# A change to a kernel

A Trainium2 kernel in raw Bass. Each change is traced through the code before it is run; then its result is given, and at the end why.

## The inputs

The reference program's inputs, by name, type and shape:

~~~text
L0_attn_x: float32 [2, 1024, 128]
L0_attn_w_q: float32 [128, 128]
L0_attn_b_q: float32 [128]
L0_attn_w_k: float32 [128, 128]
L0_attn_b_k: float32 [128]
L0_attn_w_v: float32 [128, 128]
L0_attn_b_v: float32 [128]
L0_attn_w_out: float32 [128, 128]
L0_attn_b_out: float32 [128]
L0_ffn_Wr: float32 [48, 128]
L0_ffn_W1: float32 [48, 4, 128, 128]
L0_ffn_b1: float32 [48, 4, 128]
L0_ffn_W2: float32 [48, 4, 128, 32]
L0_ffn_b2: float32 [48, 4, 32]
L1_attn_Wq: float32 [128, 128]
L1_attn_bq: float32 [128]
L1_attn_Wkd: float32 [128, 64]
L1_attn_bkd: float32 [64]
L1_attn_Wku: float32 [32, 256]
L1_attn_bku: float32 [256]
L1_attn_Wo: float32 [128, 128]
L1_attn_bo: float32 [128]
L1_ffn_centroids: float32 [8, 128]
L1_ffn_ln_g: float32 [8, 128]
L1_ffn_ln_b: float32 [8, 128]
L1_ffn_w1: float32 [8, 128, 512]
L1_ffn_b1: float32 [8, 512]
L1_ffn_w2: float32 [8, 512, 128]
L1_ffn_b2: float32 [8, 128]
~~~

## The kernel

This version passes the check below. Parts that the changes do not touch are left out, as marked.

~~~python
import concourse.bass as bass
from concourse import mybir
from contextlib import ExitStack
def build(nc, a, out):
    fp32 = mybir.dt.float32
    bf16 = mybir.dt.bfloat16
    u32 = mybir.dt.uint32
    ALU = mybir.AluOpType
    ACT = mybir.ActivationFunctionType
    AX = mybir.AxisListType
    x_dram, wr_dram = a["L0_attn_x"], a["L0_ffn_Wr"]
    B, S, D = x_dram.shape
    P = 128
    T = B * S
    NT = T // P
    BT = S // P
# ... lines 17 to 24 left out
    H1, DH = 16, 8
    SC1 = float(DH) ** -0.5
# ... lines 27 to 29 left out
    GH = 4
    NG = B * H1 // GH
    KQ = 72
    KM = KQ + 3
    NSORT = NT + E1 - 1
    NEG = -1.0e30
    STEPS = []
    for qc in range(S // 512):
# ... lines 38 to 40 left out
    NSTEP = len(STEPS)
    UNITS = []
    for u in range(8):
        UNITS += [(u // 2, 1, 4 + 2 * (u % 2)), (u // 2, 1, 5 + 2 * (u % 2)), (2 * (u // 4), 2, u % 4)]
# ... lines 45 to 51 stand in the diff
    def gathered(n):
        m = sum(1 if STEPS[i % NSTEP][2] == STEPS[i % NSTEP][1] * P else 2 for i in range(OUT0 + 1, n))
        return min(NT, m)
    def units_before(n):
        return min(NG * NU, NU + 2 + 3 * n, AHEAD + 2 * n)
    ctx = ExitStack()
    with ctx:
# ... lines 59 to 65 left out
        NACC = 4
        acc_rows = nc.dram_tensor("acc_rows", [NACC * T, D], fp32, kind="Internal").ap()
        q_scr = nc.dram_tensor("q_scr", [B, 3, NG // B, DH, GH * S], bf16, kind="Internal").ap()
        k_scr = nc.dram_tensor("k_scr", [B, 3, NG // B, DH, GH * S], bf16, kind="Internal").ap()
        m_scr = nc.dram_tensor("m_scr", [NG, 3 * GH * BT, P], bf16, kind="Internal").ap()
        xs_rows = nc.dram_tensor("xs_rows", [NSORT * P, D], fp32, kind="Internal").ap()
        ys_rows = nc.dram_tensor("ys_rows", [NSORT * P, D], fp32, kind="Internal").ap()
# ... lines 73 to 76 left out
        qk_mem = sb("qk_mem", [P, 2, T])
        qT, kT = qk_mem[:, 0, :], qk_mem[:, 1, :]
# ... lines 79 to 94 left out
        logits = mem1[:, 0:S]
# ... lines 96 to 111 left out
        probs = mem1[:, S:3 * S].rearrange("p (a s) -> p a s", a=2)
        probsT = mem1[:, 3 * S:5 * S].rearrange("p (a s) -> p a s", a=2)
# ... lines 114 to 124 left out
        b2p = mem1[0:2, S:S + NP * D].rearrange("p (n d) -> p n d", d=D)
        xg = mem1[:, 5 * S:5 * S + NP * D].rearrange("p (n d) -> p n d", d=D)
# ... lines 127 to 132 left out
        accs = w1r_flat[:, 0:NACC * T].rearrange("p (a t d) -> p a t d", a=NACC, d=D)
        identb = sb("identb", [P, P], bf16)
        causal = sb("causal", [P, P], bf16)
        before = sb("before", [P, P], bf16)
# ... lines 137 to 156 left out
        latT = w1r_flat[0:2 * LAT, NACC * T:NACC * T + T]
        parts_mem = w2s_flat.bitcast(bf16)
        parts = [parts_mem[:, 3 * T * i:3 * T * i + 3 * T].rearrange("p (a t) -> p a t", a=3) for i in range(2)]
        stack_mem = w1r_flat.bitcast(bf16)
        SM = GH * S
        def stack(side, g):
            o = (2 * (g % 3) + side) * SM
            return stack_mem[:, o:o + SM].rearrange("p (j t) -> p j t", j=GH)
        pr1 = qk_mem[:, :, :].rearrange("p a t -> p (a t)").rearrange("p (r j t) -> p r j t", r=2, j=GH)
        v_ext = xnT[:, :].rearrange("p (a t j c) -> p a t j c", a=2, t=BT, j=GH)
# ... lines 167 to 175 left out
        negm = sb("negm", [P, GH, BT])
        negr = sb("negr", [P, GH, BT])
        mparts = sb("mparts", [P, 3, GH, BT], bf16)
        mrows = sb("mrows", [3 * GH * BT, P], bf16)
        rden = sb("rden", [P, 4, GH])
# ... lines 181 to 186 left out
        tile_c = hb[:, 0, 0:NSORT * E1].rearrange("p (j e) -> p j e", e=E1)
# ... lines 188 to 193 left out
        iota_j = sb("iota_j", [P, NSORT])
        tile_f = sb("tile_f", [P, NSORT])
        tile_e = sb("tile_e", [P, NSORT], mybir.dt.int32)
# ... lines 197 to 199 left out
        pS = pb("pS", [P, 2, S])
        pT = pb("pT", [P, 2, 512])
        pM = pb("pM", [P, 512])
        pH = pb("pH", [P, 512])
        names = ("s_const s_xrows s_zero s_ones "
                 "s_st s_mv s_ve s_sd s_rstd s_xn s_wload s_wrload s_bload s_b1load s_b2load s_w2load "
                 "s_wtr s_wt s_xtr s_xt s_vo0 s_vo0e s_lg s_lgc s_pj s_pje_a s_pje_v "
                 "s_S s_max s_nm s_exp s_tr s_ev s_pv s_ri s_fin "
                 "s_t1 s_t2 s_t3 s_tf s_hb s_sl s_we s_wn s_ctr s_cc s_so "
                 "s_k1 s_w1load s_b1load1 s_cload s_wall s_xs0 s_silu s_x1 s_af s_rt s_oh s_rk s_rkc "
                 "s_q1 s_q1e s_la s_lae s_kk s_kke s_vv s_v1e s_cp s_sub s_scr "
                 "s_u s_um s_msp s_mt s_mte s_mrow s_s1 s_e1 s_sel s_pv1 s_ace s_tr1 s_rd1 s_nrm s_ve_b "
                 "s_pos s_te s_wj s_fa s_fae s_fb s_fbe s_relu s_fc s_fce s_al s_als s_gate "
                 "s_fin2 s_perm s_btr s_bte s_mscr s_ot s_ote s_pj1 s_fin1 s_vz s_vo s_smw s_lnb "
                 "s_xgt s_xge s_h s_hr s_ht s_hbias s_gelu s_y s_ysc s_accz s_sum s_out").split()
        sm = {n: sem(n) for n in names}
        s_x = [sem(f"s_xin{c}") for c in range(4)]
        s_g = [sem(f"s_gat{i}") for i in range(4)]
        s_w1 = [sem(f"s_w1_{i}") for i in range(RING)]
        s_sc = [sem(f"s_sc{i}") for i in range(2)]
        s_stk = [sem(f"s_stk{i}") for i in range(3)]
        s_ysd = [sem(f"s_ysd{i}") for i in range(2)]
# ... lines 222 to 226 left out
        acc_t = acc_rows.rearrange("(a t p) d -> p a t d", p=P, a=NACC)
        w1_v = a["L0_ffn_W1"].rearrange("e s d m -> d (e s) m")
        w2_v = a["L0_ffn_W2"].rearrange("e s m k -> m (e s) k")
        def ffn_part(n):
            m = n - FFN0
            return (m // 3, m % 3) if 0 <= m < 3 * NSORT else (-1, -1)
        def sel_count(n):
            return sum(1 for m in range(n + 1) if STEPS[m % NSTEP][2] == STEPS[m % NSTEP][1] * P)
        def ends(n):
            if n < 0 or n >= NG * NSTEP:
                return -1
            qc, kt = STEPS[n % NSTEP][:2]
            return 2 * (n // NSTEP) + qc if kt == 4 * qc + 3 else -1
        def ffn_count(n):
            return min(max(n - FFN0, 0), 3 * NSORT)
        def wait_ffn(eng, m):
            j, sub = (m - 1) // 3, (m - 1) % 3
            eng.wait_ge(sm[("s_fae", "s_fbe", "s_fce")[sub]], j + 1)
        def stack_ready(eng, g):
            eng.wait_ge(s_stk[g % 3], 16 * 18 * (g // 3 + 1))
        @block.sync
        def _(sp):
            for c in range(4):
                sp.dma_start(x_sb[:, 4 * c:4 * c + 4, :], x_t[:, 4 * c:4 * c + 4, :]).then_inc(s_x[c], 16)
            for j in range(4):
                w = a[("L0_attn_w_q", "L0_attn_w_k", "L0_attn_w_v", "L0_attn_w_out")[j]]
                sp.dma_start(w_in[:, j, :], w).then_inc(sm["s_wload"], 16)
# ... lines 254 to 283 left out
            sp.dma_start(xs_t[:, NT:NSORT, :], zer[:, 0:NSORT - NT, :]).then_inc(sm["s_xs0"], 16)
            for j in range(NACC):
                sp.dma_start(acc_t[:, j, :, :], zeros[:, :, :]).then_inc(sm["s_accz"], 16)
# ... lines 287 to 300 left out
            for p in range(RING, NP):
                sp.wait_ge(sm["s_h"], p - RING + 1)
# ... lines 303 to 305 left out
            sp.wait_ge(sm["s_h"], NP)
            for c in range(4):
                for j in range(NACC):
                    sp.dma_start(accs[:, j, 4 * c:4 * c + 4, :], acc_t[:, j, 4 * c:4 * c + 4, :]).then_inc(s_x[c], 16)
# ... lines 310 to 315 left out
            def load_stack(g):
                b, g4 = g // (NG // B), g % (NG // B)
                sp.wait_ge(sm["s_scr"], 16 * 6 * (b + 1))
                if g < 3:
                    sp.wait_ge(sm["s_vo"], g + 1)
                if g == 2:
                    sp.wait_ge(sm["s_vv"], NC)
                if g >= 3:
                    sp.wait_ge(sm["s_s1"], GH * NSTEP * (g - 2))
                for x in range(3):
                    for y in range(3):
                        r = 24 * x + 8 * y
                        for side in range(2):
                            src = (q_scr[b, x, g4], k_scr[b, y, g4])[side]
                            sp.dma_start(stack(side, g)[r:r + DH, :, :].rearrange("p j t -> p (j t)"),
                                         src).then_inc(s_stk[g % 3], 16)
            def store_parts(b):
                for st in range(3):
                    for side in range(2):
                        if st < 2:
                            sp.wait_ge(sm["s_cp"], 4 * b + 2 * st + side + 1)
                        else:
                            sp.wait_ge(sm["s_sub"], 4 * b + 2 + side + 1)
                        sp.dma_start((q_scr, k_scr)[side][b, st].rearrange("g d (j t) -> (g d j) t", j=GH),
                                     parts[side][:, st, b * S:b * S + S]).then_inc(sm["s_scr"], 16)
            def store_m(g):
                sp.wait_ge(sm["s_mte"], g + 1)
                sp.dma_start(m_scr[g], mrows[:, :]).then_inc(sm["s_mscr"], 16)
                sp.wait_ge(sm["s_mscr"], 16 * (g + 1))
                sp.dma_start(stack(0, g)[KQ:KM, :, :].rearrange("p j t -> p (j t)"),
# ... lines 346 to 355 left out
            for n in range(NG * NSTEP + 2):
                g = (n + 4) // NSTEP
                if (n + 4) % NSTEP == 0 and g < NG:
                    store_m(g)
                if n % NSTEP == 0 and n // NSTEP + 2 < NG and n:
                    load_stack(n // NSTEP + 2)
                j, sub = ffn_part(n)
                if sub == 0 and j + 3 < NSORT:
# ... lines 364 to 366 left out
                if sub == 2:
                    sp.wait_ge(sm["s_fce"], j + 1)
                    sp.dma_start(ys_rows[j * P:j * P + P, :], ys_sb[:, j % 2, :]).then_inc(s_ysd[j % 2], 16)
            for c in range(4):
                sp.wait_ge(sm["s_fin2"], 2 * c + 2)
                sp.dma_start(out_t[:, 4 * c:4 * c + 4, :], x_sb[:, 4 * c:4 * c + 4, :]).then_inc(sm["s_out"], 16)
            for i in range(2):
                sp.wait_ge(s_ysd[i], 16 * ((NSORT + 1 - i) // 2))
# ... lines 375 to 377 left out
            sp.wait_ge(sm["s_accz"], 16 * NACC)
            sp.wait_ge(sm["s_out"], 64)
        @block.gpsimd
        def _(pool):
# ... lines 382 to 391 left out
            pool.iota(iota_j[:, :], [[1, NSORT]], base=0, channel_multiplier=0, allow_small_or_imprecise_dtypes=True).then_inc(sm["s_k1"], 1)
# ... lines 393 to 415 left out
            pool.wait_ge(sm["s_accz"], 16 * NACC)
            for p in range(NP):
                if p + 6 < NP:
                    gather(p + 6)
                pool.wait_ge(sm["s_ysc"], p + 1)
                if p >= 2:
                    pool.wait_ge(s_sc[p % 2], 16 * (p // 2))
                pool.indirect_dma_start(out=acc_rows,
                                        out_offset=bass.IndirectOffsetOnAxis(ap=s_idx[:, p:p + 1], axis=0),
                                        in_=y_sb[:, p % 4, :], in_offset=None,
                                        compute_op=ALU.add).then_inc(s_sc[p % 2], 16)
            def build_v(g):
                if g >= 2:
                    pool.wait_ge(sm["s_pv1"], NSTEP * (g - 1))
                b, g4 = g // (NG // B), g % (NG // B)
                src = v_sb[:, b * BT:b * BT + BT, g4 * GH * DH:(g4 + 1) * GH * DH].rearrange("p t (j d) -> p t j d", d=DH)
                pool.tensor_copy(v_ext[:, g % 2, :, :, 0:DH], src).then_inc(sm["s_ve_b"], 1)
            pool.wait_ge(sm["s_x1"], 8)
            for g in range(3):
                pool.memset(stack(1, g)[64:KM, :, :], 1.0).then_inc(sm["s_vo"], 1)
            pool.wait_ge(sm["s_v1e"], NC)
            pool.wait_ge(sm["s_vv"], NC)
            pool.wait_ge(sm["s_vo"], 3)
            pool.memset(xnT[:, :], 0.0).then_inc(sm["s_vz"], 1)
            pool.wait_ge(sm["s_vz"], 1)
            pool.memset(v_ext[:, :, :, :, DH:DH + 1], 1.0).then_inc(sm["s_vz"], 1)
# ... lines 442 to 451 left out
            for n in range(NG * NSTEP + 2):
                if n < NG * NSTEP:
                    qc, kt, q0, cols = STEPS[n % NSTEP]
                    if q0 == kt * P:
                        pool.wait_ge(sm["s_e1"], GH * n + GH)
                        blk_ = pr1[:, n % 2, :, 0:P]
                        pool.affine_select(out=blk_, in_=blk_, compare_op=ALU.is_ge, fill=0.0, base=0,
                                           pattern=[[0, GH], [1, P]], channel_multiplier=-1).then_inc(sm["s_sel"], 1)
                for t in range(2 * n + 2, 2 * n + 4) if 2 * n + 2 < NT else ():
                    sort_tile(t)
                if n % NSTEP == NSTEP - 3 and 2 <= n // NSTEP + 1 < NG:
                    build_v(n // NSTEP + 1)
                if n == OUT0 + 1:
                    for i in range(2):
                        pool.wait_ge(s_ysd[i], 16 * ((NSORT + 1 - i) // 2))
# ... lines 467 to 470 left out
        def _(pe):
# ... lines 472 to 529 left out
            def scores(i):
# ... lines 531 to 537 left out
                for h in range(2):
                    last = nc.tensor.matmul(pS[:, i % 2, h * 512:h * 512 + 512], qT[:, i * P:i * P + P],
                                            kT[:, b * S + h * 512:b * S + h * 512 + 512], start=True, stop=True)
# ... lines 541 to 577 left out
            def spread(p):
                pe.wait_ge(s_g[p % 4], 16 * (p // 4 + 1))
                if p >= 2:
                    pe.wait_ge(sm["s_xge"], p - 1)
                nc.tensor.transpose(pT[:, p % 2, 0:P], xg[:, p, :], ident[:, :]).then_inc(sm["s_xgt"], 1)
            def up(p):
                pe.wait_ge(sm["s_xge"], p + 1)
                pe.wait_ge(s_w1[p % RING], 16 * (p // RING + 1))
                if p >= 2:
                    pe.wait_ge(sm["s_hr"], p - 1)
# ... lines 588 to 590 left out
                last.then_inc(sm["s_h"], 1)
            def turn_h(p):
                pe.wait_ge(sm["s_hr"], p + 1)
                if p >= 2:
                    pe.wait_ge(sm["s_hbias"], p - 1)
                for s in range(NS):
                    last = nc.tensor.transpose(pS[:, p % 2, 512 + P * s:512 + P * s + P], hb[:, p % 2, P * s:P * s + P], ident[:, :])
                last.then_inc(sm["s_ht"], 1)
            def down(p):
                pe.wait_ge(sm["s_gelu"], p + 1)
# ... lines 601 to 605 left out
                if p >= 2:
                    pe.wait_ge(sm["s_ysc"], p - 1)
# ... lines 608 to 615 left out
                last.then_inc(sm["s_y"], 1)
# ... lines 617 to 629 left out
            pe.wait_ge(sm["s_ysc"], NP - 1)
# ... lines 631 to 643 left out
            def make_qk(b):
                for c in (2 * b, 2 * b + 1):
                    pe.wait_ge(sm["s_xt"], NC + c + 1)
                    if b:
                        pe.wait_ge(sm["s_q1e"], c - 1)
# ... lines 649 to 653 left out
                for c in (2 * b, 2 * b + 1):
                    if b:
                        pe.wait_ge(sm["s_kke"], c - 1)
# ... lines 657 to 673 left out
            pe.wait_ge(sm["s_q1e"], NC)
# ... lines 675 to 685 left out
            def unit(u):
                g = u // NU
                j, heads, qt = UNITS[u % NU]
                if u % NU == 0:
                    stack_ready(pe, g)
                if u == 0:
                    pe.wait_ge(sm["s_kke"], NC)
                    pe.wait_ge(sm["s_rt"], 1)
                if u >= 2:
                    pe.wait_ge(sm["s_um"], u - 1)
                keys = (qt + 1) * P
                if heads == 2:
                    spans = [(j, 0, 0, keys), (j + 1, 512, 0, keys)]
                else:
                    spans = [(j, 0, 0, 512), (j, 512, 512, keys - 512)]
                for h, at, k0, w in spans:
                    diag = heads == 2 or k0
                    last = nc.tensor.matmul(pS[:, u % 2, at:at + w], stack(0, g)[0:KQ, h, qt * P:qt * P + P],
                                            stack(1, g)[0:KQ, h, k0:k0 + w], start=True, stop=not diag)
                    if diag:
                        last = nc.tensor.matmul(pS[:, u % 2, at + w - P:at + w], identb[:, :], causal[:, :],
                                                start=False, stop=True)
                last.then_inc(sm["s_u"], 1)
            def turn_m(g):
                pe.wait_ge(sm["s_msp"], 5 * g + 5)
                nc.tensor.transpose(pH[:, :].bitcast(bf16)[0:3 * GH * BT, 0:P],
                                    mparts[:, :, :, :].rearrange("p a j t -> p (a j t)"), identb[:, :]).then_inc(sm["s_mt"], 1)
            def score(n, j):
                e = GH * n + j
# ... lines 715 to 718 left out
                if n == SPREAD0:
                    pe.wait_ge(sm["s_um"], NG * NU)
                elif n > SPREAD0:
                    pe.wait_ge(sm["s_e1"], e - GH + 1)
# ... lines 723 to 725 left out
                nc.tensor.matmul(bank, stack(1, g)[0:KM, j, kt * P:kt * P + P],
                                 stack(0, g)[0:KM, j, q0:q0 + cols], start=True, stop=True).then_inc(sm["s_s1"], 1)
            def weigh(n):
                g = n // NSTEP
                qc, kt, q0, cols = STEPS[n % NSTEP]
                pe.wait_ge(sm["s_e1"], GH * n + GH)
# ... lines 732 to 737 left out
                for j in range(GH):
# ... lines 739 to 742 left out
            def turn_acc(r):
                pe.wait_ge(sm["s_ace"], r + 1)
                for t in range(4):
                    last = nc.tensor.transpose(pM[:, t * P:t * P + P], acc_sb[:, r % 2, t * P:t * P + P], ident[:, :])
                last.then_inc(sm["s_tr1"], 1)
            def ffn(j, sub):
                if sub == 0:
# ... lines 750 to 753 left out
                elif sub == 1:
# ... lines 755 to 765 left out
                    last.then_inc(sm["s_fc"], 1)
            def turn_heads(c):
                pe.wait_ge(sm["s_nrm"], NG * (c // 2 + 1) - 1 + c % 2)
                if c:
                    pe.wait_ge(sm["s_fin1"], c)
                else:
                    pe.wait_ge(sm["s_fce"], NSORT)
                for t in range(4):
                    last = nc.tensor.transpose(pH[:, t * P:t * P + P], o_sb[:, 4 * c + t, :], ident[:, :])
                last.then_inc(sm["s_ot"], 1)
            def project1(c):
                pe.wait_ge(sm["s_ote"], c + 1)
                for t in range(4):
                    last = nc.tensor.matmul(pH[:, t * P:t * P + P], hs[:, c % 2, t * P:t * P + P], wo1[:, :],
                                            start=True, stop=True)
                last.then_inc(sm["s_pj1"], 1)
            for u in range(NU):
                unit(u)
# ... lines 784 to 786 left out
            for u in range(NU, units_before(0)):
                unit(u)
            pe.wait_ge(sm["s_rkc"], 1)
            for n in range(NG * NSTEP + 2):
                last_step = n >= NG * NSTEP
                units = range(units_before(n), units_before(n + 1))
                if not last_step:
                    score(n, 0)
                for u in units[:1]:
# ... lines 796 to 805 stand in the diff
                    if ffn_count(n):
                        wait_ffn(pe, ffn_count(n))
                    turn_m((n + 4) // NSTEP)
                if not last_step:
                    score(n, 3)
                if 1 <= n <= NG * NSTEP:
                    weigh(n - 1)
                j, sub = ffn_part(n)
                if sub >= 0:
                    pe.wait_ge(sm["s_mte"], min(NG, 1 + (n + 4) // NSTEP))
                    ffn(j, sub)
# ... lines 817 to 824 left out
        def _(dve):
            def ln_var(turn_, tiles, first=None):
# ... lines 827 to 830 left out
                if first is not None:
                    dve.wait_ge(sm["s_mv"], turn_ * NT + n1)
                    nc.vector.tensor_scalar(var_e[:, first:n1], mv[:, first:n1, 1], EPS, None, ALU.add).then_inc(sm["s_ve"], 1)
            def ln_rstd(k, n0, n1):
# ... lines 835 to 842 left out
                nc.vector.tensor_scalar(nw_, nw_, -0.5, 1.5, ALU.mult, ALU.add).then_inc(sm["s_rstd"], 1)
# ... lines 844 to 846 left out
            def ln_apply(tiles, src, dst):
                for t in tiles:
                    nc.vector.tensor_scalar(dst[:, t, :], src[:, t, :], mv[:, t, 0:1], rstd[:, t:t + 1],
                                            ALU.subtract, ALU.mult).then_inc(sm["s_xn"], 1)
            def route_a(dve):
# ... lines 852 to 854 left out
                wide = amax[:, :].unsqueeze(2).to_broadcast([P, NT, E1])
# ... lines 856 to 858 left out
                em = em8[:, :].unsqueeze(1).to_broadcast([P, NT, E1])
# ... lines 860 to 863 left out
                em_w = emin[:, :].unsqueeze(2).to_broadcast([P, NT, E1])
# ... lines 865 to 869 left out
            def route_b(dve):
# ... lines 871 to 877 left out
                src = rank[:, 1, :, :]
                for k in range(4):
                    sh, dst = 1 << k, cum[:, k % 2, :, :]
                    step(nc.vector.tensor_copy(dst[:, 0:sh, :], src[:, 0:sh, :]))
                    step(nc.vector.tensor_tensor(dst[:, sh:NT, :], src[:, sh:NT, :], src[:, 0:NT - sh, :], ALU.add))
                    src = dst
                count = src[:, NT - 1, :].unsqueeze(2).to_broadcast([P, E1, NT])
                step(nc.vector.tensor_tensor(full[:, :, :], count, m128[:, :].unsqueeze(1).to_broadcast([P, E1, NT]), ALU.is_gt))
                step(nc.vector.tensor_reduce(ctile[:, 0, :], full[:, :, :], AX.X, ALU.add))
                step(nc.vector.tensor_copy(ctile[:, 1, :], ctile[:, 0, :]))
                for e in range(1, E1):
                    step(nc.vector.tensor_tensor(ctile[:, 1, e:e + 1], ctile[:, 1, e:e + 1], ctile[:, 1, e - 1:e], ALU.add))
                step(nc.vector.tensor_tensor(ctile[:, 2, :], ctile[:, 1, :], ctile[:, 0, :], ALU.subtract))
                base = ctile[:, 2, :].unsqueeze(1).to_broadcast([P, NT, E1])
                step(nc.vector.tensor_tensor(cand[:, :, :], src, rank[:, 1, :, :], ALU.subtract))
                step(nc.vector.scalar_tensor_tensor(cand[:, :, :], base, float(P), cand[:, :, :], ALU.mult, ALU.add))
                nc.vector.tensor_tensor(tile_c[:, :, :], ctile[:, 1, :].unsqueeze(1).to_broadcast([P, NSORT, E1]),
                                        iota_j[:, :].unsqueeze(2).to_broadcast([P, NSORT, E1]), ALU.is_le).then_inc(sm["s_te"], 1)
                dve.wait_ge(sm["s_te"], 1)
                nc.vector.tensor_reduce(tile_f[:, :], tile_c[:, :, :], AX.X, ALU.add).then_inc(sm["s_te"], 1)
# ... lines 898 to 900 left out
                nc.vector.tensor_tensor(cand[:, :, :], cand[:, :, :], rank[:, 0, :, :], ALU.add).then_inc(sm["s_te"], 1)
# ... lines 902 to 904 left out
                nc.vector.tensor_reduce(pos_f[:, :], cand[:, :, :], AX.X, ALU.add).then_inc(sm["s_te"], 1)
# ... lines 906 to 908 left out
            nc.vector.memset(half_off[64:P, :], float(S)).then_inc(sm["s_ones"], 1)
# ... lines 910 to 913 left out
            for h in range(2):
                for c in (2 * h, 2 * h + 1):
                    dve.wait_ge(s_x[c], 16)
# ... lines 917 to 924 left out
            nc.vector.tensor_tensor(bvo[:, 0, :], pH[:, P:2 * P], bvo[:, 1, :], ALU.add).then_inc(sm["s_vo0e"], 1)
# ... lines 926 to 935 left out
            for dst_, src_ in ((brow_p, brow_qk[:, :]), (wqp, wq1[:, :]), (wkp, wku[:, 0:P])):
                nc.vector.tensor_copy(dst_[:, :].rearrange("p (g d j) -> p g d j", d=DH, j=GH),
                                      src_.rearrange("p (g j d) -> p g d j", d=DH, j=GH)).then_inc(sm["s_perm"], 1)
            def finish(i):
# ... lines 940 to 942 left out
                if i == 0:
                    dve.wait_ge(sm["s_accz"], 16 * NACC)
                    dve.wait_ge(sm["s_xs0"], 32)
                dve.wait_ge(sm["s_ri"], i + 1)
                nc.vector.scalar_tensor_tensor(s_sb[:, i, :], (pM, pH)[i % 2][:, 0:D], rinv[:, i:i + 1], bvo[:, 0, :],
                                               ALU.mult, ALU.add).then_inc(sm["s_fin"], 1)
# ... lines 949 to 953 left out
            def top_round(r):
# ... lines 955 to 958 left out
                r8 = slice(8 * r, 8 * r + 8)
# ... lines 960 to 963 left out
            def merge():
                dve.wait_ge(sm["s_t2"], CAP // 8)
                dve.wait_ge(sm["s_ones"], 6)
                nc.vector.tensor_scalar(top_f[:, :], top_i[:, :], half_off[:, 0:1], None, ALU.add).then_inc(sm["s_tf"], 1)
# ... lines 968 to 973 left out
                nc.vector.tensor_tensor(slot_d[:, :], lo_i, hi_i, ALU.subtract).then_inc(sm["s_sl"], 1)
# ... lines 975 to 978 left out
                for j in range(2):
                    nc.vector.tensor_tensor(slots[:, 2 + j, :], slot_d[:, :], hi_i, ALU.add).then_inc(sm["s_sl"], 1)
            def weights():
# ... lines 982 to 984 left out
                nc.vector.tensor_scalar(slots[:, 0:2, :], slot_m[:, :].unsqueeze(1).to_broadcast([E0, 2, CAP]),
                                        slot_s[:, 2:3], None, ALU.mult).then_inc(sm["s_sl"], 1)
            def columns():
                dve.wait_ge(sm["s_ctr"], 1)
                for h in range(2):
                    part = slice(64 * h, 64 * h + 64)
                    for k, dst_ in ((0, w_col), (1, i_col)):
                        src = pM[part, 256 + E0 * k:256 + E0 * k + E0].rearrange("p (n two) -> p n two", two=2)
                        nc.vector.tensor_copy(dst_[part, :], src[:, :, h]).then_inc(sm["s_cc"], 1)
                dve.wait_ge(sm["s_cc"], 4)
                nc.vector.tensor_copy(g_idx[:, :], i_col[:, :]).then_inc(sm["s_so"], 1)
                nc.vector.tensor_tensor(s_idx[:, :], i_col[:, :], s_off[:, :], ALU.add).then_inc(sm["s_so"], 1)
# ... lines 997 to 1010 left out
            def lift(p):
                dve.wait_ge(sm["s_xgt"], p + 1)
                if p >= 2:
                    dve.wait_ge(sm["s_h"], p - 1)
                nc.vector.tensor_copy(xgT[:, p % 2, :], pT[:, p % 2, 0:P]).then_inc(sm["s_xge"], 1)
            def scale_y(p):
                dve.wait_ge(sm["s_y"], p + 1)
                if p >= 4:
                    dve.wait_ge(s_sc[p % 2], 16 * (p // 2 - 1))
                nc.vector.tensor_scalar(y_sb[:, p % 4, :], (pM, pH)[p % 2][:, 0:D], w_col[:, p:p + 1], None,
                                        ALU.mult).then_inc(sm["s_ysc"], 1)
            lift(0)
            def bias_h(p):
                dve.wait_ge(sm["s_ht"], p + 1)
                if p >= 2:
                    dve.wait_ge(sm["s_y"], p - 1)
                nc.vector.tensor_tensor(hg[:, p % 2, :].rearrange("p (e s c) -> p e s c", e=2, s=NS),
                                        pS[:, p % 2, 512:1024].rearrange("p (s e c) -> p e s c", s=NS, e=2),
                                        b1T[:, 2 * NS * p:2 * NS * (p + 1)].rearrange("p (e s) -> p e s", e=2)
                                        .unsqueeze(3).to_broadcast([P, 2, NS, 64]), ALU.add).then_inc(sm["s_hbias"], 1)
# ... lines 1031 to 1035 left out
                if p >= 2:
                    scale_y(p - 2)
            bias_h(NP - 1)
            scale_y(NP - 2)
            scale_y(NP - 1)
            dve.wait_ge(sm["s_xrows"], 64)
            def join_layers(b):
                for c in (2 * b, 2 * b + 1):
                    t4 = slice(4 * c, 4 * c + 4)
                    dve.wait_ge(s_x[c], 16 + 16 * NACC)
                    nc.vector.tensor_tensor(accs[:, 0:2, t4, :], accs[:, 0:2, t4, :], accs[:, 2:4, t4, :], ALU.add).then_inc(sm["s_sum"], 1)
                    dve.wait_ge(sm["s_sum"], 2 * c + 1)
                    nc.vector.tensor_tensor(accs[:, 0, t4, :], accs[:, 0, t4, :], accs[:, 1, t4, :], ALU.add).then_inc(sm["s_sum"], 1)
                for c in (2 * b, 2 * b + 1):
                    t4 = slice(4 * c, 4 * c + 4)
                    dve.wait_ge(sm["s_silu"], c + 1)
                    nc.vector.tensor_tensor(s_sb[:, t4, :], s_sb[:, t4, :], accs[:, 1, t4, :], ALU.mult).then_inc(sm["s_x1"], 1)
                    dve.wait_ge(sm["s_x1"], 2 * c + 1)
                    nc.vector.tensor_tensor(x_sb[:, t4, :], x_sb[:, t4, :], s_sb[:, t4, :], ALU.add).then_inc(sm["s_x1"], 1)
                    dve.wait_ge(sm["s_x1"], 2 * c + 2)
                    for t in range(4 * c, 4 * c + 4):
                        nc.vector.bn_stats(stats[:, t, :], x_sb[:, t, :]).then_inc(sm["s_st"], 1)
                ln_var(1, range(b * BT, b * BT + BT), b * BT)
            def experts_stats(b):
                for t in range(b * BT, b * BT + BT):
                    dve.wait_ge(sm["s_xn"], NT + t + 1)
                    nc.vector.bn_stats(stats[:, t, :], xn[:, t, :]).then_inc(sm["s_st"], 1)
                ln_var(2, range(b * BT, b * BT + BT), 0 if b == B - 1 else None)
            def take_parts(b):
                bs = slice(b * S, b * S + S)
                for st in range(2):
                    for side in range(2):
                        dve.wait_ge(sm["s_cp"], 4 * b + 2 * st + side + 1)
                        rest = qk_mem[:, side, bs]
                        nc.vector.tensor_tensor(parts[side][:, 2, bs] if st else rest, rest, parts[side][:, st, bs],
                                                ALU.subtract).then_inc(sm["s_sub"], 1)
            join_layers(0)
            ln_rstd(2, 0, BT)
            ln_apply(range(BT), x_sb, xn)
            dve.wait_ge(sm["s_btr"], 2)
            nc.vector.tensor_tensor(brow1[:, 1, :], brow1[:, 1, :], pH[:, 0:P], ALU.add).then_inc(sm["s_bte"], 1)
            join_layers(1)
            ln_rstd(3, BT, NT)
            ln_apply(range(BT, NT), x_sb, xn)
            experts_stats(0)
            take_parts(0)
            experts_stats(1)
            take_parts(1)
            dve.wait_ge(sm["s_af"], 1)
            nc.vector.tensor_copy(aff[:, :, :].rearrange("p t e -> p (t e)"), pS[:, 0, 0:NT * E1]).then_inc(sm["s_rt"], 1)
            route_a(dve)
            ln_rstd(4, 0, NT)
            nc.vector.scalar_tensor_tensor(nbias[:, :], mv[:, :, 0], -1.0, rstd[:, :], ALU.mult, ALU.mult).then_inc(sm["s_lnb"], 1)
            def unit(u):
                g = u // NU
                j, heads, qt = UNITS[u % NU]
                dve.wait_ge(sm["s_u"], u + 1)
                if u % NU == 0 and g:
                    dve.wait_ge(sm["s_msp"], 5 * g)
                keys = (qt + 1) * P
                if heads == 2:
                    nc.vector.tensor_reduce(negm[:, j:j + 2, qt],
                                            pS[:, u % 2, :].rearrange("p (a k) -> p a k", a=2)[:, :, 0:keys],
                                            AX.X, ALU.max, negate=True).then_inc(sm["s_um"], 1)
                else:
                    nc.vector.tensor_reduce(negm[:, j, qt:qt + 1], pS[:, u % 2, 0:keys],
                                            AX.X, ALU.max, negate=True).then_inc(sm["s_um"], 1)
                if u % NU == NU - 1:
                    split_m(g)
            def split_m(g):
# ... lines 1106 to 1110 left out
                nc.vector.tensor_tensor(negr[:, :, :], negm[:, :, :], mparts[:, 0, :, :], ALU.subtract).then_inc(sm["s_msp"], 1)
# ... lines 1112 to 1114 left out
                nc.vector.tensor_tensor(negr[:, :, :], negr[:, :, :], mparts[:, 1, :, :], ALU.subtract).then_inc(sm["s_msp"], 1)
                dve.wait_ge(sm["s_msp"], 5 * g + 4)
                nc.vector.tensor_copy(mparts[:, 2, :, :], negr[:, :, :]).then_inc(sm["s_msp"], 1)
            def rows_m(g):
# ... lines 1119 to 1121 left out
                nc.vector.tensor_copy(mrows[:, :], pH[:, :].bitcast(bf16)[0:3 * GH * BT, 0:P]).then_inc(sm["s_mte"], 1)
# ... lines 1123 to 1137 left out
            def add_bias(c):
                dve.wait_ge(sm["s_pj1"], c + 1)
                if c == 0:
                    dve.wait_ge(sm["s_fc"], NSORT)
                nc.vector.tensor_tensor(s_fin[:, 4 * c:4 * c + 4, :], pH[:, :].rearrange("p (t d) -> p t d", d=D),
                                        brow1[:, 1:2, :].to_broadcast([P, 4, D]), ALU.add).then_inc(sm["s_fin1"], 1)
            def weigh_experts(c):
                if c == 0:
                    dve.wait_ge(sm["s_al"], 1)
                    nc.vector.tensor_scalar(alpha[:, 1, :], alpha[:, 0, :], 1.0, None, ALU.add).then_inc(sm["s_als"], 1)
# ... lines 1148 to 1151 left out
                for t in range(4 * c, 4 * c + 4):
                    nc.vector.scalar_tensor_tensor(f_sb[:, t, :], f_sb[:, t, :], alpha[:, 2, t:t + 1], xn[:, t, :],
                                                   ALU.mult, ALU.add).then_inc(sm["s_als"], 1)
            def normalise(r):
                g, qc = r // 2, r % 2
                b, g4 = g // (NG // B), g % (NG // B)
                dve.wait_ge(sm["s_tr1"], r + 1)
                acc = pM[:, :].rearrange("p (t j c) -> p t j c", t=4, j=GH)
                nc.vector.reciprocal(rden[:, :, :], acc[:, :, :, DH]).then_inc(sm["s_rd1"], 1)
                dve.wait_ge(sm["s_rd1"], r + 1)
                t0 = b * BT + 4 * qc
                o = o_sb[:, t0:t0 + 4, g4 * GH * DH:(g4 + 1) * GH * DH].rearrange("p t (j d) -> p t j d", d=DH)
                nc.vector.tensor_tensor(o, acc[:, :, :, 0:DH], rden[:, :, :].unsqueeze(3).to_broadcast([P, 4, GH, DH]),
                                        ALU.mult).then_inc(sm["s_nrm"], 1)
            for u in range(NU):
                unit(u)
# ... lines 1168 to 1171 left out
            for u in range(NU, units_before(0)):
                unit(u)
            route_b(dve)
            dve.wait_ge(sm["s_scr"], 16 * 12)
            for n in range(NG * NSTEP + 2):
                j, sub = ffn_part(n - 1)
                if sub == 1:
# ... lines 1179 to 1181 left out
                    nc.vector.tensor_tensor(hs[:, j % 2, :].rearrange("p (c t) -> p c t", c=FC),
                                            pH[:, :].rearrange("p (c t) -> p c t", c=FC),
                                            s_tile[:, j % 2, 0:FC].unsqueeze(2).to_broadcast([P, FC, P]),
                                            ALU.add).then_inc(sm["s_fbe"], 1)
                if sub == 2:
                    dve.wait_ge(sm["s_fc"], j + 1)
                    if j >= 2:
                        dve.wait_ge(s_ysd[j % 2], 16 * (j // 2))
                    nc.vector.tensor_tensor(ys_sb[:, j % 2, :], pH[:, 0:D], b2_tile[:, j % 2, :],
                                            ALU.add).then_inc(sm["s_fce"], 1)
# ... lines 1192 to 1201 stand in the diff
                    fetch_w(0)
# ... lines 1203 to 1209 stand in the diff
                        weigh_experts(c)
            weigh_experts(NC - 1)
            def combine(c):
                t4 = slice(4 * c, 4 * c + 4)
                dve.wait_ge(sm["s_gate"], c + 1)
                dve.wait_ge(sm["s_fin1"], c + 1)
                nc.vector.tensor_tensor(s_fin[:, t4, :], s_fin[:, t4, :], f_sb[:, t4, :], ALU.mult).then_inc(sm["s_fin2"], 1)
                dve.wait_ge(sm["s_fin2"], 2 * c + 1)
                nc.vector.tensor_tensor(x_sb[:, t4, :], x_sb[:, t4, :], s_fin[:, t4, :], ALU.add).then_inc(sm["s_fin2"], 1)
# ... lines 1219 to 1224 left out
        def _(act):
            def first_tokens_out(c):
                act.wait_ge(sm["s_xtr"], c + 1)
                nc.scalar.copy(xnT[:, c * 512:c * 512 + 512], pT[:, (c + 1) % 2, :]).then_inc(sm["s_xt"], 1)
# ... lines 1229 to 1232 left out
            nc.scalar.copy(w_T[:, :, :].rearrange("p a b -> p (a b)"), pT[:, 0, :]).then_inc(sm["s_wt"], 1)
# ... lines 1234 to 1237 left out
            nc.scalar.copy(wr_T[:, 0:E0], pM[:, 0:E0]).then_inc(sm["s_wt"], 1)
            nc.scalar.copy(bvT[:, :], pM[:, 320:448]).then_inc(sm["s_wt"], 1)
            nc.scalar.copy(b1T[:, :], pM[:, 64:64 + E0 * NS]).then_inc(sm["s_wt"], 1)
            nc.scalar.copy(cenT[:, :], pM[:, 256:256 + E1]).then_inc(sm["s_wt"], 1)
            nc.scalar.copy(smallT[:, :], pM[:, 272:272 + 6 * E1]).then_inc(sm["s_wt"], 1)
# ... lines 1243 to 1258 left out
            for i in range(NT):
                exps(i)
                for h in range(2):
# ... lines 1262 to 1264 left out
                    nc.scalar.copy(probsT[:, i % 2, h * 512:h * 512 + 512], pT[:, h, :]).then_inc(sm["s_ev"], 1)
# ... lines 1266 to 1269 left out
            def gelu_h(p):
                act.wait_ge(sm["s_hbias"], p + 1)
                nc.scalar.activation(hg[:, p % 2, :], hg[:, p % 2, :], ACT.Gelu).then_inc(sm["s_gelu"], 1)
            for p in range(NP):
                act.wait_ge(sm["s_h"], p + 1)
                if p >= 2:
                    act.wait_ge(sm["s_ht"], p - 1)
                nc.scalar.copy(hb[:, p % 2, :], pS[:, p % 2, 0:512]).then_inc(sm["s_hr"], 1)
                if p:
                    gelu_h(p - 1)
            gelu_h(NP - 1)
            def silus(b):
                for c in (2 * b, 2 * b + 1):
                    t4 = slice(4 * c, 4 * c + 4)
                    act.wait_ge(sm["s_sum"], 2 * c + 2)
                    nc.scalar.activation(accs[:, 1, t4, :], accs[:, 0, t4, :], ACT.Silu).then_inc(sm["s_silu"], 1)
            def roots(k, bt):
                act.wait_ge(sm["s_ve"], k + 1)
                nc.scalar.activation(sdev[:, bt], var_e[:, bt], ACT.Sqrt).then_inc(sm["s_sd"], 1)
            def tokens_out(b):
                for c in (2 * b, 2 * b + 1):
                    act.wait_ge(sm["s_xtr"], NC + c + 1)
                    nc.scalar.copy(xnT[:, c * 512:c * 512 + 512], pT[:, c % 2, :]).then_inc(sm["s_xt"], 1)
            def q_out(b):
                for c in (2 * b, 2 * b + 1):
                    act.wait_ge(sm["s_q1"], c + 1)
                    nc.scalar.activation(qT[:, c * 512:c * 512 + 512], pS[:, 0, (c % 2) * 512:(c % 2) * 512 + 512],
                                         ACT.Identity, bias=bcol1[:, 0:1]).then_inc(sm["s_q1e"], 1)
# ... lines 1298 to 1302 left out
            def k_out(b):
                for c in (2 * b, 2 * b + 1):
                    act.wait_ge(sm["s_kk"], c + 1)
                    nc.scalar.activation(kT[:, c * 512:c * 512 + 512], pS[:, 1, (c % 2) * 512:(c % 2) * 512 + 512],
                                         ACT.Identity, bias=bcol1[:, 1:2]).then_inc(sm["s_kke"], 1)
            def v_out(b):
                for c in (2 * b, 2 * b + 1):
                    act.wait_ge(sm["s_vv"], c + 1)
                    nc.scalar.copy(v_sb[:, 4 * c:4 * c + 4, :],
                                   (pM, pH)[c % 2][:, :].rearrange("p (t d) -> p t d", d=D)).then_inc(sm["s_v1e"], 1)
            def part(b, st):
                if st == 0:
                    act.wait_ge(sm["s_q1e"], 2 * b + 2)
                    act.wait_ge(sm["s_kke"], 2 * b + 2)
                bs = slice(b * S, b * S + S)
                for side in range(2):
                    if st:
                        act.wait_ge(sm["s_sub"], 4 * b + 2 * (st - 1) + side + 1)
                    nc.scalar.copy(parts[side][:, st, bs], qk_mem[:, side, bs]).then_inc(sm["s_cp"], 1)
            silus(0)
            roots(2, slice(0, BT))
            act.wait_ge(sm["s_btr"], 1)
            nc.scalar.copy(bcol1[:, :], pM[:, 0:2]).then_inc(sm["s_bte"], 1)
            nc.scalar.copy(bvT[:, :], pM[:, P:2 * P]).then_inc(sm["s_bte"], 1)
            act.wait_ge(sm["s_bte"], 2)
            tokens_out(0)
            silus(1)
            q_out(0)
            latents(0)
            roots(3, slice(BT, NT))
            k_out(0)
            part(0, 0)
            tokens_out(1)
            part(0, 1)
            v_out(0)
            q_out(1)
            latents(1)
            k_out(1)
            for st in range(2):
                part(1, st)
            v_out(1)
            roots(4, slice(0, NT))
            act.wait_ge(sm["s_lnb"], 1)
            for t in range(NT):
                if t == 0:
                    act.wait_ge(sm["s_x1"], 8)
                nc.scalar.activation(s_sb[:, t, :], xn[:, t, :], ACT.Identity, bias=nbias[:, t:t + 1],
# ... lines 1350 to 1352 left out
            def exps2(n, a):
                qc, kt, q0, cols = STEPS[n % NSTEP]
                act.wait_ge(sm["s_s1"], GH * n + 2 * a + 2)
# ... lines 1356 to 1359 left out
            def exps1(n, j):
                qc, kt, q0, cols = STEPS[n % NSTEP]
                act.wait_ge(sm["s_s1"], GH * n + j + 1)
# ... lines 1363 to 1365 left out
            def move_heads(c):
                act.wait_ge(sm["s_ot"], c + 1)
                nc.scalar.copy(hs[:, c % 2, :], pH[:, :]).then_inc(sm["s_ote"], 1)
            for n in range(NG * NSTEP + 2):
# ... lines 1370 to 1372 left out
                elif n < NG * NSTEP:
                    exps2(n, 0)
                j, sub = ffn_part(n - 1)
                if sub == 0:
# ... lines 1377 to 1382 left out
                if sub == 1:
# ... lines 1384 to 1391 left out
                elif n < NG * NSTEP:
                    exps2(n, 1)
                r = ends(n - 1)
                if r >= 0:
# ... lines 1396 to 1398 left out
                    nc.scalar.copy(acc_sb[:, r % 2, :], pM[:, :]).then_inc(sm["s_ace"], 1)
            def gate(c):
                t4 = slice(4 * c, 4 * c + 4)
                act.wait_ge(sm["s_als"], 2 + 4 * c + 4)
                nc.scalar.activation(f_sb[:, t4, :], f_sb[:, t4, :], ACT.Silu).then_inc(sm["s_gate"], 1)
# ... lines 1404 to 1428 left out
~~~

## The check

Each version is built for the chip and then run in the instruction-level simulator with its race detector on. The run must end, and the outputs must be finite and agree with the reference within bounds. A version can fail by a data race, a semaphore race, a deadlock, NaN or inf, wrong values, a read of memory that it has not written, or a refusal by the build. The simulator fills memory that was never written with NaN and refuses most reads of bytes that still belong to an earlier tile.

## Change 1, to the kernel above

~~~diff
--- before.py
+++ after.py
@@ -45,7 +45,7 @@
     NU = len(UNITS)
     SLOT_STEP = 12
     AHEAD = NU + 8
-    FFN0 = 12
+    FFN0 = 11
     OUT0 = FFN0 + 3 * NSORT + 1
     OUTS = [OUT0, OUT0 + 3, NG * NSTEP - 6]
     SPREAD0 = (NG * NU - AHEAD) // 2
@@ -796,10 +796,10 @@
                     unit(u)
                 if not last_step:
                     score(n, 1)
+                if n >= 2 and ends(n - 2) >= 0:
+                    turn_acc(ends(n - 2))
                 for u in units[1:]:
                     unit(u)
-                if n >= 2 and ends(n - 2) >= 0:
-                    turn_acc(ends(n - 2))
                 if not last_step:
                     score(n, 2)
                 if (n + 4) % NSTEP == 0 and (n + 4) // NSTEP < NG:
@@ -1192,10 +1192,13 @@
                 for c, first in enumerate(OUTS):
                     if n == first + 2:
                         add_bias(c)
-                for u in range(units_before(n), units_before(n + 1)):
+                units = range(units_before(n), units_before(n + 1))
+                for u in units[:1]:
                     unit(u)
                 if n >= 2 and ends(n - 2) >= 0:
                     normalise(ends(n - 2))
+                for u in units[1:]:
+                    unit(u)
                 if (n + 4) % NSTEP == 0 and (n + 4) // NSTEP < NG:
                     rows_m((n + 4) // NSTEP)
                 if n == FFN0 - 2:
@@ -1203,7 +1206,7 @@
                 if n == FFN0 - 1:
                     fetch_w(1)
                 j, sub = ffn_part(n)
-                if sub == 1 and 1 <= j and j + 1 < NSORT:
+                if sub == 0 and 1 <= j and j + 1 < NSORT:
                     fetch_w(j + 1)
                 for c in range(NC - 1):
                     if n == NG * NSTEP - 6 + 2 * c:
~~~

### Trace

1. The hunks in order.
 - `FFN0 = 12` becomes 11. This shifts `OUT0`, the first two `OUTS`, `ffn_part`, `ffn_count` and `gathered`.
 - PE: `turn_acc(ends(n - 2))` moves from after `units[1:]` to before it. It writes pM, reads acc_sb and uses s_ace and s_tr1.
 - DVE: the unit loop is split, and `normalise` now sits after `units[:1]`. It reads pM and writes rden and o_sb.
 - DVE: `fetch_w(j + 1)` moves from sub 1 to sub 0, for j ≥ 1. Its body is left out. By its name and the neighbouring lines it concerns s_tile, b2_tile and the weight tiles, under s_we, s_wn or s_wj.

2. Constants. STEPS takes 512-column query chunks. With S = 1024 (BT = 8), qc=0 has kt 0..3 and qc=1 has kt 0..7, so NSTEP = 12. B = 2, H1 = 16 and GH = 4 give NG = 8 and 96 steps. NT = 16 and NU = 24, so AHEAD = 32. E1 is in left-out lines; wr_T and cenT sizes do not fix it. If E1 = 8, NSORT = 23, 3·23 = 69, and OUT0 moves from 82 to 81. OUTS becomes [81, 84, 90].

3. PE and DVE order for units and turn_acc. At n with ends(n-2) ≥ 0, PE now issues unit(first), score 1, turn_acc, the remaining units. DVE issues unit(first), normalise, the remaining units. Could the two wait on each other? PE unit u waits `s_um >= u - 1`, so unit u needs DVE's unit u-2. With two units in a step, u and u+1, PE's u+1 needs DVE's u-1, from an earlier step. With three (u, u+1, u+2), PE's u+2 needs DVE's u, which precedes normalise. turn_acc needs s_ace r+1, which ACT issues at the end of its step n-1 and which depends on weigh(n-2), issued by PE in step n-1. No cycle closes there.

4. pM reuse. weigh(n-1) writes pM later in PE step n. After ends(n-2), the next accumulation begins with weigh(n-1) in step n and must wait for normalise to read pM. Its guard lies in left-out lines 732 to 737. Both old and new order place turn_acc before weigh, and normalise depends only on s_tr1 and s_rd1. DVE's normalise now comes earlier, so that wait can only be met sooner. The remaining DVE units need PE units issued after turn_acc and before weigh, so no loop arises.

5. Do units in pS meet turn_acc's banks? Units use pS and turn_acc uses pM, which are separate. `dve.wait_ge(sm["s_rd1"], r + 1)` still separates the reciprocal from its consumer. acc_sb's ACT writer precedes through s_ace.

6. FFN0 shift against turn_m and rows_m on pH. In PE step n, `(n + 4) % 12 == 0` gives n = 8, 20, 32 and so on. turn_m writes pH after `wait_ffn(pe, ffn_count(n))`. At n=8 ffn_count = 0. At n=20 ffn_count = 9: part m=9 is j=2, sub=2, and the wait is s_fce ≥ 3. Formerly it was 8: sub 1, s_fbe ≥ 3. Who satisfies it? DVE handles ffn_part(n-1) at step n, so at DVE step 20 it is ffn_part(19) = 8, j=2, sub=2, issued before rows_m. It needs s_fc ≥ 3, which PE issues in its step 19. DVE's sub 2 also waits `s_ysd[0] >= 16`, the SP store of j=0. No cycle: SP's store of j=0 sits in SP step 13.

7. SP order at n=20. `store_m(2)` waits s_mte ≥ 3, DVE step 20's rows_m, before SP stores ys of sub 2. With FFN0=11, ffn_part(19) has sub 2, so SP issued ys j=2 at step 19. At n=20 sub is 0. All store_m steps in the loop are ≡ 8 mod 12, and (8-11) mod 3 = 0, so inside the FFN's steps store_m coincides with sub 0. The next sub 2 store, j=3 at step 22, is not needed by rows_m at 20. PE's `s_mte >= min(NG, 1 + (n+4)//NSTEP)` at n=20 needs 3, rows_m(2) in DVE step 20.

8. Does DVE reach rows_m(2) without PE's later ffn at step 20? Its fetch_w is below rows_m, so that call cannot precede it.

9. fetch_w moves one step earlier. At DVE step n with `ffn_part(n)` sub 0, the read of b2_tile for j-1 has already been issued in that step. The body of fetch_w is left out, so its protection cannot be closed and carries no weight here.

10. E1 checked rather than assumed: `cenT` reads pM from 256, `smallT` reads `272:272 + 6 * E1`, and `bvT` starts at 320. 6·8 = 48 fills 272..320 exactly, which supports E1 = 8 and NSORT = 23.

11. The end of the FFN. `m < 69` makes the last ffn step n = 11 + 68 = 79; before it was 80. The last turn_m is n = 80 (84 / 12 = 7, below NG). Which PE wait follows turn_m(7) and covers DVE's read of pH in `rows_m(7)`? The printed `pe.wait_ge(sm["s_mte"], min(NG, 1 + (n + 4) // NSTEP))` is under `if sub >= 0`. At n=80 it used to demand s_mte ≥ 8. Now sub is -1 at n=80, and the last such wait, at 79, demands 1 + 83//12 = 7.

12. Next pH writer: `turn_heads(0)`, whose `OUTS[0]` is 81. It waits `s_nrm >= 8*1 - 1 + 0 = 7`, reached with group 3, and `s_fce >= 23`. DVE's 23rd s_fce comes in step 80 from ffn_part(79), ahead of rows_m(7) in the same step. Neither covers the mrows copy. It then transposes into all of pH.

13. Could another edge close it? Units end at units_before(80) = 192, so `s_um >= 192` at SPREAD0 = 80 is met before rows_m(7). Scores at 80 to 83 belong to group 6; group 7's stack, which needs store_m(7), is first used at 84. score's s_e1 waits reach ACT, whose printed exps wait only on s_s1. ends(78..82) is -1, so no normalise intervenes. The call site of turn_heads is left out, but its printed body has no s_mte wait.

14. The riskier moves, turn_acc and normalise, hold on the printed waits. The FFN0 shift removes the only printed wait protecting pH between rows_m(7) and turn_heads(0): a PE write against a DVE read in one bank, which the Trainium skill's PSUM page says must be semaphore-guarded by bank. The forecast is a data race on pH near n = 81, ahead of any wrong mrows value.

Verdict before the run: it fails with a data race (chance of passing: 10 in 100).

### Result

The version failed with a data race.

~~~text
PsumBankConflict: PSUM bank conflict (core 0): PE WRITE(pH) and the earlier DVE READ(pH) both use PSUM bank 7, partitions 0-31, and nothing orders them: the earlier instruction is DVE instruction #796 and engine PE is only synchronized with DVE instructions through #795.
Prior Instruction I-7145 : DVE TensorCopy wait:S[s_mscr]>=112 out=[dt.bfloat16@mrows_set:[[128, 96], [1, 128]]] in=[dt.bfloat16@pH_set:[[1024, 96], [1, 128]]]  update:S[s_mte]++1
Current Instruction I-4582 :  PE Matmult wait:S[s_fce]>=23 out=[dt.float32@pH_set:[[512, 128], [1, 128]]] in=[dt.float32@ident_set:[[128, 128], [1, 128]], dt.float32@w2s_set:[[6144, 128], [1, 128]]] start_tensor_calc=True stop_tensor_calc=True is_transpose=True tile_size=(128, 128) tile_position=(0, 0) 
~~~

## Trying a fix

Steps 11 and 12 found this fault. DVE #796 is `rows_m(7)`, its `s_mscr` wait of 112 being 16 * 7; the PE transpose is `turn_heads(0)`, which waits only for `s_fce` 23. That increment precedes the copy, so it leaves PE at #795. The repair must supply `s_mte` 8.

~~~diff
--- before.py
+++ after.py
@@ -771,4 +771,5 @@
                 else:
                     pe.wait_ge(sm["s_fce"], NSORT)
+                    pe.wait_ge(sm["s_mte"], NG)
                 for t in range(4):
                     last = nc.tensor.transpose(pH[:, t * P:t * P + P], o_sb[:, 4 * c + t, :], ident[:, :])
~~~

`s_mte` reaches NG = 8 only when the copy in `rows_m(7)` has finished, so no write of `turn_heads(0)` can meet it. Later calls follow in PE order. The copy needs `turn_m(7)` of PE step 80, ahead of `OUTS[0]` = 81, so the wait should not deadlock. The remaining risk is a second fault behind this one, in the earlier `fetch_w` or the shifted output steps, whose bodies are partly left out. Chance of passing: 86 in 100.

The patched version passed the check.

The run confirms that the missing edge was the reported one; the patched version was not run on a chip. The patch cures the fault, keeps the whole change and gives up only the overlap that raced. "waits only for `s_fce` 23" is false: `pe.wait_ge(sm["s_nrm"], NG * (c // 2 + 1) - 1 + c % 2)` adds `s_nrm` ≥ 7. Placing the call at step 81 guesses at left-out lines. `fetch_w` was not tested alone.

## Why change 1 failed

Guard by bank × quadrant: the message and the Trainium skill's PSUM page agree. With FFN0 = 12 two waits protected the copy: the one in PE step 80, and `s_fce` ≥ 23, whose last increment came in DVE step 81, after it. On a chip an overlap risks PSUM_COLLISION and wrong data; a transpose landing before the copy would also replace the maxima (not run).

The trace in hindsight. Steps 11 and 12 decided it, and they hold. Step 14 is false where it says that the shift removes the only printed wait protecting pH: the `s_fce` wait in `turn_heads(0)` also ordered the pair before the change, and the shift took away that cover as well. Step 13 is loose on group 7's stack: the units read its rows 0 to KQ from step 68 on, and only the rows that `store_m(7)` writes are first read at 84; the conclusion stands. The failing run fits NSORT = 23 from step 10, and shows that no hidden edge orders the pair, which step 13 left open. Step 13 rested on the left-out call site of `turn_heads` and on the STEPS order. Steps 4 and 9 left the guard of `weigh` and the body of `fetch_w` unseen; the patched version keeps both moves and passed with them.

To carry over. When a phase is shifted by a step, recompute at its last trip every wait that sits under the phase's own condition, and check whether the next writer of the same PSUM bank relied on that wait for an unrelated reader.
